# A change to a kernel

A Trainium2 kernel in raw Bass. Each change is traced through the code before it is run; then its result is given, and at the end why.

## The inputs

From the reference program:

~~~python
kernel_name = 'mk_adaln_ffn_d1_seqx_r8_98e348'
~~~

The reference program's inputs, by name, type and shape:

~~~text
x: float32 [128, 32, 256]
itok_B_1_198: int32 [128]
L0_cond_weights: float32 [200, 32, 32]
L0_ffn_gate_w: float32 [32, 256]
L0_ffn_gate_bias: float32 [32]
L0_ffn_fc1_w: float32 [128, 256]
L0_ffn_fc2_w: float32 [256, 128]
L0_ffn_w1: float32 [32, 128, 128]
L0_ffn_w2: float32 [32, 128, 128]
L0_ffn_shared_up_w: float32 [512, 256]
L0_ffn_shared_down_w: float32 [256, 512]
~~~

## The kernel

This version passes the check below. Parts that the changes do not touch are left out, as marked.

~~~python
from contextlib import ExitStack
import concourse.bass as bass
from concourse import mybir
B, C, H = 128, 32, 256
STATES = 200
EXPERTS, LAT, INTER = 32, 128, 128
GROUPS, TOP_GROUPS, TOP_K = 4, 2, 8
GROUP_SIZE = EXPERTS // GROUPS
SHARED = 512
ROUTED_SCALE = 2.5
P = 128
TOKENS = B * C
PASSES = 2
PASS_TOKENS = TOKENS // PASSES
BANK = 512
BLOCKS = PASS_TOKENS // BANK
TILES = PASS_TOKENS // P
BT = TILES // BLOCKS
BATCH_TILE = P // C
HALVES = H // P
TILES_OF_BANK = BANK // H
UNIT = 2 * BANK
SHARED_CHUNKS = SHARED // P
SHARED_UNITS = BLOCKS * 2
TOKEN_HALVES = PASS_TOKENS // UNIT
EXPERT_UNITS = EXPERTS * TOKEN_HALVES
UNITS = SHARED_UNITS + EXPERT_UNITS
W_CHUNK = 4
W_CHUNKS = EXPERTS // W_CHUNK
SMALL_SPLITS = 4
RAW_EXPERTS = 8
RAW_LOADS = EXPERTS // RAW_EXPERTS
ROOT_BEHIND = 3
TRANSPOSE_S_BEHIND = 6
BIG = 1e38
TAKEN = -3e38
TINY = 1e-30
DMA = 16
# ... lines 39 to 43 left out
SMALL = GATE0 + HALVES * P
def adaln_ffn(nc, x, cond, cond_w, gate_w, gate_b, fc1_w, fc2_w, w1, w2, up_w, down_w, out):
    f32, f32r, i32 = mybir.dt.float32, mybir.dt.float32r, mybir.dt.int32
    ALU, ACT, AX = mybir.AluOpType, mybir.ActivationFunctionType, mybir.AxisListType
    x_rows = x.rearrange("b c h -> (b c) h").rearrange("(n p) h -> p n h", p=P)
    out_rows = out.rearrange("b c h -> (b c) h").rearrange("(n p) h -> p n h", p=P)
    cond_dram = nc.dram_tensor("cond_dram", (B, C, C), f32).ap()
    s_dram = nc.dram_tensor("s_dram", (EXPERTS, PASS_TOKENS), f32).ap()
    with ExitStack() as ctx:
        def sb(name, shape, dt=f32):
            return ctx.enter_context(nc.sbuf_tensor(name, shape, dt))
        def sem(name):
            return ctx.enter_context(nc.semaphore(name))
        def sems(name, n):
            return [sem(f"{name}{i}") for i in range(n)]
        x_in = sb("x_in", [P, TILES, H])
        x_res = sb("x_res", [P, TILES, H])
        cond_bd = sb("cond_bd", [P, TILES, P])
        cond_sb = sb("cond_sb", [B, 1], i32)
        xc_hi = sb("xc_hi", [P, HALVES, PASS_TOKENS], f32r)
        xc_lo = sb("xc_lo", [P, HALVES, PASS_TOKENS], f32r)
        lat_hi = sb("lat_hi", [P, PASS_TOKENS], f32r)
        lat_lo = sb("lat_lo", [P, PASS_TOKENS], f32r)
        small_hi = sb("small_hi", [P, SMALL], f32r)
        small_lo = sb("small_lo", [P, SMALL], f32r)
        experts_w = sb("experts_w", [P, 2, EXPERTS, P])
        w1_ring = sb("w1_ring", [P, 2, 2, P], f32r)
        w2_ring = sb("w2_ring", [P, 2, 2, P], f32r)
        unsplit = sb("unsplit", [P, 2, 2, P])
        scale_ring = sb("scale_ring", [P, 4, UNIT])
        scaled = sb("scaled", [P, 2, UNIT])
        act_full = sb("act_full", [P, 2, UNIT])
        act_hi = sb("act_hi", [P, 2, UNIT], f32r)
        act_lo = sb("act_lo", [P, 2, UNIT], f32r)
        s_t = sb("s_t", [P, BANK])
# ... lines 79 to 82 left out
        before = sb("before", [P, GROUPS, GROUPS])
        scores, biased, work, masked, left, cw, root, s_tok = (
            scale_ring[:, n // 2, (n % 2) * BANK:(n % 2 + 1) * BANK].rearrange("q (n e) -> q n e", e=EXPERTS)
            for n in range(8))
        top8 = sb("top8", [P, TILES, 8])
        first = sb("first", [P, TILES, GROUPS])
        count = sb("count", [P, TILES, GROUPS])
        second = sb("second", [P, TILES, GROUPS])
        group_score = sb("group_score", [P, TILES, GROUPS])
        group_gt = sb("group_gt", [P, TILES, GROUPS, GROUPS])
        group_eq = sb("group_eq", [P, TILES, GROUPS, GROUPS])
        total = sb("total", [P, TILES])
        raw_up = scaled[:, 0, :].rearrange("p (k h) -> p k h", h=H)
        raw_down = scaled[:, 1, :].rearrange("p (a m) -> p a m", m=SHARED)
        raw_fc1 = act_full[:, 0, 0:H]
        raw_fc2 = act_full[:, 0, H:2 * H].rearrange("p (a l) -> p a l", l=LAT)
        raw_gate = act_full[0:EXPERTS, 0, 2 * H:3 * H]
        scores_t = act_full[:, 1, 0:BANK]
        cond_rows = scale_ring[:, 3, :]
        h_banks = ctx.enter_context(nc.psum_tensor("h_banks", [P, 2, UNIT], f32))
        y_banks = ctx.enter_context(nc.psum_tensor("y_banks", [P, 2, UNIT], f32))
        def per_half(t):
            return t.rearrange("q (a e) -> q a e", a=HALVES)
        def routed_banks(p, q):
            return (h_banks if p == PASSES - 1 and q < 2 else y_banks)[:, q % 2, :]
        gate_banks = per_half(y_banks[:, 0, 2 * H:2 * H + HALVES * EXPERTS])
        def gate_columns(weights):
            return per_half(weights[:, GATE0:SMALL])[:, :, 0:EXPERTS]
        x_loaded = sems("x_loaded", BLOCKS)
        cond_idx_loaded = sem("cond_idx_loaded")
        bias_loaded = sem("bias_loaded")
        up_loaded = sem("up_loaded")
        down_loaded = sem("down_loaded")
        small_loaded = sem("small_loaded")
        raw_loaded = sems("raw_loaded", RAW_LOADS)
        cond_gathered = sem("cond_gathered")
        cond_stored = sem("cond_stored")
        cond_loaded = sem("cond_loaded")
        s_stored = sem("s_stored")
        scale_loaded = sems("scale_loaded", 4)
        out_stored = sems("out_stored", BLOCKS)
        const_step = sem("const_step")
        consts_ready = sem("consts_ready")
        cond_zeroed = sem("cond_zeroed")
        gate_zeroed = sem("gate_zeroed")
        split_step = sem("split_step")
        w1_split = sem("w1_split")
        w2_split = sem("w2_split")
        wt_ready = sem("wt_ready")
        experts_transposed = sem("experts_transposed")
        xc_ready = sem("xc_ready")
        logits_ready = sem("logits_ready")
        lat_ready = sem("lat_ready")
        h_ready = sem("h_ready")
        down_done = sem("down_done")
        scores_transposed = sem("scores_transposed")
        s_t_ready = sem("s_t_ready")
        experts_done = sem("experts_done")
        fc2_done = sem("fc2_done")
        table_loaded = sem("table_loaded")
        wt_hi = sem("wt_hi")
        experts_copied = sem("experts_copied")
        xc_hi_ready = sem("xc_hi_ready")
        lat_hi_ready = sem("lat_hi_ready")
        scores_t_ready = sem("scores_t_ready")
        scores_ready = sem("scores_ready")
        root_ready = sem("root_ready")
        relu_ready = sem("relu_ready")
# ... lines 151 to 164 left out
        routed_added = sem("routed_added")
        block = ctx.enter_context(nc.Block())
        def three(w_hi, w_lo, v_hi, v_lo):
            return ((w_hi, v_hi), (w_lo, v_hi), (w_hi, v_lo))
        @block.sync
        def _(sp):
            sp.dma_start(cond_sb[:, :], cond.rearrange("(b a) -> b a", a=1)).then_inc(cond_idx_loaded, DMA)
            sp.dma_start(raw_up, up_w.rearrange("(k p) h -> p k h", p=P)).then_inc(up_loaded, DMA)
            sp.dma_start(raw_down, down_w.rearrange("(a p) m -> p a m", p=P)).then_inc(down_loaded, DMA)
            sp.dma_start(raw_fc1, fc1_w).then_inc(small_loaded, DMA)
            sp.dma_start(raw_fc2, fc2_w.rearrange("(a p) l -> p a l", p=P)).then_inc(small_loaded, DMA)
            sp.dma_start(raw_gate, gate_w).then_inc(small_loaded, DMA)
            def load_x(p, b):
                sp.dma_start(x_in[:, BT * b:BT * (b + 1), :],
                             x_rows[:, p * TILES + BT * b:p * TILES + BT * (b + 1), :]).then_inc(x_loaded[b], DMA)
            def load_cond(p):
                for j in range(BATCH_TILE):
                    sp.dma_start(
                        cond_bd[C * j:C * (j + 1), :, C * j:C * (j + 1)],
                        cond_dram[p * TILES * BATCH_TILE:(p + 1) * TILES * BATCH_TILE]
                        .rearrange("(g j) c d -> j c g d", j=BATCH_TILE)[j],
                    ).then_inc(cond_loaded, DMA)
            sp.wait_ge(cond_gathered, DMA)
            sp.dma_start(cond_dram.rearrange("b c d -> b (c d)"), cond_rows).then_inc(cond_stored, DMA)
            load_x(0, 0)
            sp.wait_ge(cond_zeroed, 1)
            sp.wait_ge(cond_stored, DMA)
            load_cond(0)
            for b in range(1, BLOCKS):
                load_x(0, b)
            for c in range(RAW_LOADS):
                experts = slice(c * RAW_EXPERTS, (c + 1) * RAW_EXPERTS)
                for w, src in enumerate((w1, w2)):
                    sp.dma_start(experts_w[:, w, experts, :], src[experts].rearrange("e p i -> p e i"))\
                        .then_inc(raw_loaded[c], DMA)
            def load_scale(slot, e, half):
                src = s_dram[bass.ds(e, 1), half * UNIT:(half + 1) * UNIT]
                sp.dma_start(scale_ring[:, slot, :], src.to_broadcast([P, UNIT]))\
                    .then_inc(scale_loaded[slot], DMA)
            for p in range(PASSES):
                sp.wait_ge(s_t_copied, p + 1)
                for j in range(BT):
                    sp.dma_start(
                        s_dram.rearrange("e (b j t) -> j e b t", b=BLOCKS, j=BT)[j],
                        s_t[EXPERTS * j:EXPERTS * (j + 1), :].rearrange("e (b t) -> e b t", b=BLOCKS),
                    ).then_inc(s_stored, DMA)
                sp.wait_ge(s_stored, (p + 1) * BT * DMA)
                for slot in range(4):
                    load_scale(slot, slot // 2, slot % 2)
                if p + 1 < PASSES:
                    sp.wait_ge(xc_ready, (p + 1) * BLOCKS)
                    load_cond(p + 1)
                    for b in range(BLOCKS):
                        sp.wait_ge(shared_added, p * BLOCKS + b + 1)
                        load_x(p + 1, b)
                with sp.Fori(0, EXPERTS // 2 - 1) as i:
                    for slot in range(4):
                        sp.wait_ge(scaled_ready, 4 * i + (p * EXPERT_UNITS + slot + 1))
                        load_scale(slot, 2 * i + (slot // 2 + 2), slot % 2)
                for q in range(BLOCKS):
                    sp.wait_ge(routed_added, p * BLOCKS + q + 1)
                    sp.dma_start(out_rows[:, p * TILES + BT * q:p * TILES + BT * (q + 1), :],
                                 x_res[:, BT * q:BT * (q + 1), :]).then_inc(out_stored[q], DMA)
            for q in range(BLOCKS):
                sp.wait_ge(out_stored[q], PASSES * DMA)
        @block.gpsimd
        def _(pool):
            pool.memset(zero[:, :], 0.0).then_inc(const_step, 1)
            pool.memset(ident[:, :], 0.0).then_inc(const_step, 1)
            pool.memset(before[:, :, :], 0.0).then_inc(const_step, 1)
            pool.wait_ge(const_step, 3)
            pool.affine_select(out=ident[:, :], in_=ident[:, :], compare_op=ALU.not_equal, fill=1.0, base=0,
                               pattern=[[-1, P]], channel_multiplier=1).then_inc(consts_ready, 1)
            pool.wait_ge(cond_idx_loaded, DMA)
            pool.indirect_dma_start(
                cond_rows, None, cond_w.rearrange("s c d -> s (c d)"),
                bass.IndirectOffsetOnAxis(ap=cond_sb[:, 0:1], axis=0)).then_inc(cond_gathered, DMA)
            pool.dma_start(bias_sb[:, :], gate_b.rearrange("(a e) -> a e", a=1).to_broadcast([P, EXPERTS]))\
                .then_inc(bias_loaded, DMA)
            pool.affine_select(out=before[:, :, :], in_=before[:, :, :], compare_op=ALU.is_ge, fill=1.0, base=0,
                               pattern=[[-1, GROUPS], [1, GROUPS]], channel_multiplier=0).then_inc(consts_ready, 1)
            pool.memset(cond_bd[:, :, :], 0.0).then_inc(cond_zeroed, 1)
            pool.memset(small_hi[:, GATE0:SMALL].bitcast(f32), 0.0).then_inc(gate_zeroed, 1)
            pool.memset(small_lo[:, GATE0:SMALL].bitcast(f32), 0.0).then_inc(gate_zeroed, 1)
            def split(p, w, slot, e):
                ring, ready = ((w1_ring, w1_split), (w2_ring, w2_split))[w]
                source = experts_w[:, w, bass.ds(e, 1), :].rearrange("q a i -> q (a i)")
                pool.tensor_copy(unsplit[:, slot, w, :], source).then_inc(split_step, 1)
                pool.tensor_copy(ring[:, slot, 0, :], source).then_inc(split_step, 1)
                pool.wait_ge(split_step, 4 * e + (p * 4 * EXPERTS + 2 * w + 2))
                pool.tensor_tensor(ring[:, slot, 1, :], unsplit[:, slot, w, :], ring[:, slot, 0, :].bitcast(f32),
                                   ALU.subtract)\
                    .then_inc(ready, 1)
            for p in range(PASSES):
                if p == 0:
                    pool.wait_ge(experts_copied, 2 * W_CHUNKS)
                else:
                    pool.wait_ge(experts_done, p * EXPERT_UNITS)
                for slot in range(2):
                    for w in range(2):
                        split(p, w, slot, slot)
                with pool.Fori(0, EXPERTS // 2 - 1) as i:
                    for k in range(2):
                        pool.wait_ge(h_ready, 4 * i + (p * UNITS + SHARED_UNITS + 2 * k + 2))
                        split(p, 0, k, 2 * i + (k + 2))
                        pool.wait_ge(experts_done, 4 * i + (p * EXPERT_UNITS + 2 * k + 2))
                        split(p, 1, k, 2 * i + (k + 2))
        @block.tensor
        def _(pe):
            def transpose_chunk(jobs):
                for dst, src, n in jobs:
                    last = pe.transpose(dst, src, ident[0:n, 0:n])
                last.then_inc(wt_ready, 1)
# ... lines 278 to 283 left out
            transpose_chunk([(h_banks[:, 1, k * H + a * P:k * H + (a + 1) * P],
                              raw_down[:, a, k * P:(k + 1) * P], P)
                             for k in range(SHARED_CHUNKS) for a in range(HALVES)])
            pe.wait_ge(small_loaded, 3 * DMA)
            transpose_chunk([(y_banks[:, 0, a * LAT:(a + 1) * LAT], raw_fc1[:, a * P:(a + 1) * P], P)
                             for a in range(HALVES)]
                            + [(y_banks[:, 0, H + a * P:H + (a + 1) * P], raw_fc2[:, a, :], P)
                               for a in range(HALVES)]
                            + [(y_banks[:, 0, 2 * H + a * EXPERTS:2 * H + (a + 1) * EXPERTS],
                                raw_gate[:, a * P:(a + 1) * P], EXPERTS) for a in range(HALVES)])
            def transpose_experts(n):
                c, w = divmod(n, 2)
                if n % (2 * RAW_EXPERTS // W_CHUNK) == 0:
                    pe.wait_ge(raw_loaded[c * W_CHUNK // RAW_EXPERTS], 2 * DMA)
                if n == 0:
                    pe.wait_ge(scores_ready, 1)
                if n >= 2:
                    pe.wait_ge(experts_copied, n - 1)
                for e in range(W_CHUNK):
                    last = pe.transpose(y_banks[:, 1, (n % 2) * BANK + e * P:(n % 2) * BANK + (e + 1) * P],
                                        experts_w[:, w, c * W_CHUNK + e, :], ident[:, :])
                last.then_inc(experts_transposed, 1)
            def project(p, b):
                pe.wait_ge(x_loaded[b], (p + 1) * DMA)
                pe.wait_ge(cond_loaded, (p + 1) * (BATCH_TILE * DMA))
                if b >= 2:
                    pe.wait_ge(xc_hi_ready, p * BLOCKS + b - 1)
# ... lines 311 to 314 left out
                else:
                    pe.wait_ge(scaled_ready, p * EXPERT_UNITS - 1 + b)
                for a in range(HALVES):
                    for g in range(BT):
# ... lines 319 to 346 left out
            def shared_up(p, u):
# ... lines 348 to 351 left out
                else:
                    pe.wait_ge(relu_ready, p * SHARED_UNITS + u - 1)
                for m in range(2):
                    k = 2 * (u % 2) + m
# ... lines 356 to 358 left out
                    for n, (w, v) in enumerate(terms):
                        last = pe.matmul(h_banks[:, u % 2, m * BANK:(m + 1) * BANK], w, v,
                                         start=n == 0, stop=n == len(terms) - 1)
                last.then_inc(h_ready, 1)
            def shared_down(p, u):
                b, slot = divmod(u, 2)
                pe.wait_ge(act_hi_ready, p * UNITS + u + 1)
                pe.wait_ge(act_lo_ready, p * UNITS + u + 1)
                if u == 0:
                    pe.wait_ge(lat_hi_ready, p * BLOCKS + 3)
# ... lines 369 to 371 left out
                for j in range(BT):
                    terms = []
                    for m in range(2):
                        k = 2 * slot + m
                        cols = slice(m * BANK + j * P, m * BANK + (j + 1) * P)
                        terms += three(act_hi[:, slot, cols], act_lo[:, slot, cols],
                                       *(w[:, DOWN0 + k * H:DOWN0 + (k + 1) * H] for w in (small_hi, small_lo)))
                    for n, (v, w) in enumerate(terms):
                        last = pe.matmul(y_banks[:, 0, j * H:(j + 1) * H], v, w,
                                         start=slot == 0 and j % TILES_OF_BANK == 0 and n == 0,
                                         stop=slot == 1 and j % TILES_OF_BANK == TILES_OF_BANK - 1
                                         and n == len(terms) - 1)
                last.then_inc(down_done, 1)
            def transpose_scores(p):
                pe.wait_ge(lat_hi_ready, (p + 1) * BLOCKS)
                pe.wait_ge(lat_lo_ready, (p + 1) * BLOCKS)
                pe.wait_ge(scores_t_ready, (p + 1) * BLOCKS)
                for j in range(BT):
                    last = pe.transpose(y_banks[:, 1, j * P:(j + 1) * P], scores_t[:, j * P:(j + 1) * P], ident[:, :])
                last.then_inc(scores_transposed, 1)
            def transpose_s(p):
                pe.wait_ge(experts_copied, 2 * W_CHUNKS)
                pe.wait_ge(s_ready, p + 1)
                for b in range(BLOCKS):
                    last = pe.transpose(y_banks[:, 1, BANK + b * P:BANK + (b + 1) * P],
                                        s_tok[:, BT * b:BT * (b + 1), :].rearrange("t j e -> t (j e)"), ident[:, :])
                last.then_inc(s_t_ready, 1)
            def transpose_pair(p, k):
                if p == 0 and k < W_CHUNKS:
                    transpose_experts(2 * k)
                    transpose_experts(2 * k + 1)
            def expert_up(slot, half, split_experts):
                if half == 0:
                    pe.wait_ge(w1_split, split_experts)
                for m in range(2):
                    cols = slice(half * UNIT + m * BANK, half * UNIT + (m + 1) * BANK)
                    terms = three(w1_ring[:, slot, 0], w1_ring[:, slot, 1], lat_hi[:, cols], lat_lo[:, cols])
                    for n, (w, v) in enumerate(terms):
                        last = pe.matmul(h_banks[:, half, m * BANK:(m + 1) * BANK], w, v, start=n == 0, stop=n == 2)
                last.then_inc(h_ready, 1)
            def expert_down(slot, half, split_experts, unit, first_expert=False, last_expert=False):
                if half == 0:
                    pe.wait_ge(w2_split, split_experts)
                pe.wait_ge(act_hi_ready, unit + 1)
                terms = three(w2_ring[:, slot, 0], w2_ring[:, slot, 1], act_hi[:, half, :], act_lo[:, half, :])
                for n, (w, v) in enumerate(terms):
                    if n == 2:
                        pe.wait_ge(act_lo_ready, unit + 1)
                    for m in range(2):
                        last = pe.matmul(y_banks[:, half, m * BANK:(m + 1) * BANK], w, v[:, m * BANK:(m + 1) * BANK],
                                         start=first_expert and n == 0, stop=last_expert and n == 2)
                last.then_inc(experts_done, 1)
            def up_and_down(p, e, k, first=False):
                unit = 2 * e + (p * UNITS + SHARED_UNITS + 2 * k)
                for half in range(TOKEN_HALVES):
                    pe.wait_ge(scaled_ready, 2 * e + (p * EXPERT_UNITS + 2 * k + half + 1))
                    expert_up((k + 1) % 2, half, e + (p * EXPERTS + k + 2))
                    if first:
                        pe.wait_ge(shared_added, (p + 1) * BLOCKS)
                        pe.wait_ge(s_t_copied, p + 1)
                    expert_down(k % 2, half, e + (p * EXPERTS + k + 1), unit + half, first_expert=first)
            def fc2(p, q):
                pe.wait_ge(y_hi_ready, p * BLOCKS + q + 1)
                pe.wait_ge(y_lo_ready, p * BLOCKS + q + 1)
                if p == PASSES - 1 and q < 2:
                    pe.wait_ge(scaled_ready, (p + 1) * EXPERT_UNITS - 1 + q)
                else:
                    pe.wait_ge(y_lo_ready, p * BLOCKS + 2 * (q % 2) + 2)
                    if p < PASSES - 1 and q >= 2:
                        pe.wait_ge(routed_added, p * BLOCKS + q - 1)
                for j in range(BT):
# ... lines 443 to 450 left out
            for p in range(PASSES):
# ... lines 452 to 481 left out
                for half in range(TOKEN_HALVES):
                    pe.wait_ge(relu_ready, (p + 1) * SHARED_UNITS - 1 + half)
                    expert_up(0, half, p * EXPERTS + 1)
                shared_down(p, SHARED_UNITS - 2)
# ... lines 486 to 497 left out
        def _(act):
            def round_chunk(c, dst, src):
                act.wait_ge(wt_ready, c + 1)
                act.activation(dst, src, ACT.Copy).then_inc(wt_hi, 1)
            act.wait_ge(const_step, 1)
            act.activation(table_load[:, :], zero[:, :], ACT.Sigmoid).then_inc(table_loaded, 1)
# ... lines 504 to 506 left out
            act.wait_ge(gate_zeroed, 2)
            act.activation(gate_columns(small_hi), gate_banks, ACT.Copy).then_inc(wt_hi, 1)
            def round_projection(p, b):
                act.wait_ge(xc_ready, p * BLOCKS + b + 1)
                act.activation(xc_hi[:, :, b * BANK:(b + 1) * BANK],
                               h_banks[:, b % 2, :].rearrange("q (a t) -> q a t", a=HALVES), ACT.Copy)\
                    .then_inc(xc_hi_ready, 1)
            def score_and_round_latent(p, b):
                act.wait_ge(logits_ready, p * BLOCKS + b + 1)
                act.activation(scores_t[b * EXPERTS:(b + 1) * EXPERTS, :], y_banks[0:EXPERTS, b % 2, BANK:2 * BANK],
                               ACT.Sigmoid).then_inc(scores_t_ready, 1)
                act.wait_ge(lat_ready, p * BLOCKS + b + 1)
                act.activation(lat_hi[:, b * BANK:(b + 1) * BANK], y_banks[:, b % 2, 0:BANK], ACT.Copy)\
                    .then_inc(lat_hi_ready, 1)
            def copy_experts(n):
                c, w = divmod(n, 2)
                act.wait_ge(experts_transposed, n + 1)
                act.activation(experts_w[:, w, c * W_CHUNK:(c + 1) * W_CHUNK, :].rearrange("q e i -> q (e i)"),
                               y_banks[:, 1, (n % 2) * BANK:(n % 2 + 1) * BANK], ACT.Copy).then_inc(experts_copied, 1)
            def relu_shared(p, u):
                act.wait_ge(h_ready, p * UNITS + u + 1)
                if p > 0 or u >= 2:
                    act.wait_ge(act_full_ready, p * UNITS + u - 1)
                act.activation(scaled[:, u % 2, :], h_banks[:, u % 2, :], ACT.Relu).then_inc(relu_ready, 1)
            def square_shared(p, u):
                act.wait_ge(relu_ready, p * SHARED_UNITS + u + 1)
                if u >= 2:
                    act.wait_ge(down_done, p * SHARED_UNITS + u - 1)
                elif p > 0:
                    act.wait_ge(fc2_done, p * BLOCKS)
                act.activation(act_hi[:, u % 2, :], scaled[:, u % 2, :], ACT.Square).then_inc(act_hi_ready, 1)
                if p > 0 or u >= 2:
                    act.wait_ge(act_lo_ready, p * UNITS + u - 1)
                act.activation(act_full[:, u % 2, :], scaled[:, u % 2, :], ACT.Square).then_inc(act_full_ready, 1)
            def square(p, half, e):
                act.wait_ge(scaled_ready, 2 * e + (p * EXPERT_UNITS + half + 1))
                act.activation(act_hi[:, half, :], scaled[:, half, :], ACT.Square).then_inc(act_hi_ready, 1)
                act.wait_ge(act_lo_ready, 2 * e + (p * UNITS + SHARED_UNITS + half - 1))
                act.activation(act_full[:, half, :], scaled[:, half, :], ACT.Square).then_inc(act_full_ready, 1)
            def round_output(p, q):
                act.wait_ge(experts_done, (p + 1) * EXPERT_UNITS - 1 + q // 2)
                cols = slice((q % 2) * BANK, (q % 2 + 1) * BANK)
                act.activation(act_hi[:, q // 2, cols], y_banks[:, q // 2, cols], ACT.Copy).then_inc(y_hi_ready, 1)
            def copy_pair(p, k):
                if p == 0 and k < W_CHUNKS:
                    copy_experts(2 * k)
                    copy_experts(2 * k + 1)
            for p in range(PASSES):
                for b in range(BLOCKS):
                    if p > 0 and b in (0, 1):
                        round_projection(p, b)
                        round_output(p - 1, 2 * b)
                        round_output(p - 1, 2 * b + 1)
                    else:
                        round_projection(p, b)
                    if p == 0 and b >= 2:
                        score_and_round_latent(p, b - 2)
                for b in range(2 if p == 0 else 0, BLOCKS):
                    score_and_round_latent(p, b)
                relu_shared(p, 0)
                act.wait_ge(scores_transposed, p + 1)
                act.activation(scores.rearrange("q (b j) e -> q b j e", b=BLOCKS),
                               y_banks[:, 1, 0:BANK].rearrange("q (j b e) -> q b j e", j=BT, b=BLOCKS), ACT.Copy)\
                    .then_inc(scores_ready, 1)
                square_shared(p, 0)
# ... lines 572 to 575 left out
                copy_pair(p, 1)
                for u in range(2, SHARED_UNITS - 1):
                    copy_pair(p, 2 * u - 2)
                    square_shared(p, u)
# ... lines 580 to 582 left out
                    if u == TRANSPOSE_S_BEHIND - 1:
                        act.wait_ge(s_t_ready, p + 1)
                        if p > 0:
                            act.wait_ge(s_stored, p * (BT * DMA))
                        act.activation(s_t[:, :], y_banks[:, 1, BANK:2 * BANK], ACT.Copy).then_inc(s_t_copied, 1)
                    relu_shared(p, u + 1)
                    copy_pair(p, 2 * u - 1)
                square_shared(p, SHARED_UNITS - 1)
                for half in range(TOKEN_HALVES):
                    act.wait_ge(down_done, (p + 1) * SHARED_UNITS - 1 + half)
                    square(p, half, 0)
                with act.Fori(1, EXPERTS) as e:
                    for half in range(TOKEN_HALVES):
                        act.wait_ge(experts_done, 2 * e + (p * EXPERT_UNITS + half - 1))
                        square(p, half, e)
            for q in range(BLOCKS):
                round_output(PASSES - 1, q)
        @block.vector
        def _(dve):
            def rest_of_chunk(c, dst, src, hi):
                dve.wait_ge(wt_hi, c + 1)
                dve.tensor_tensor(dst, src, hi.bitcast(f32), ALU.subtract).then_inc(wt_lo, 1)
            rest_of_chunk(0, small_lo[:, UP0:DOWN0], h_banks[:, 0, :], small_hi[:, UP0:DOWN0])
            rest_of_chunk(1, small_lo[:, DOWN0:FC1_0], h_banks[:, 1, :], small_hi[:, DOWN0:FC1_0])
# ... lines 607 to 609 left out
            def rest_of_projection(p, b):
                dve.wait_ge(xc_hi_ready, p * BLOCKS + b + 1)
                cols = slice(b * BANK, (b + 1) * BANK)
                dve.tensor_tensor(xc_lo[:, :, cols], h_banks[:, b % 2, :].rearrange("q (a t) -> q a t", a=HALVES),
                                  xc_hi[:, :, cols].bitcast(f32), ALU.subtract).then_inc(xc_lo_ready, 1)
            def rest_of_latent(p, b):
                dve.wait_ge(lat_hi_ready, p * BLOCKS + b + 1)
                cols = slice(b * BANK, (b + 1) * BANK)
                dve.tensor_tensor(lat_lo[:, cols], y_banks[:, b % 2, 0:BANK], lat_hi[:, cols].bitcast(f32),
                                  ALU.subtract).then_inc(lat_lo_ready, 1)
            def relu_and_scale(half, scale_slot, loads, unit):
                dve.wait_ge(h_ready, unit + 1)
                dve.wait_ge(scale_loaded[scale_slot], loads * DMA)
                dve.wait_ge(act_full_ready, unit - 1)
                dve.scalar_tensor_tensor(scaled[:, half, :], h_banks[:, half, :], 0.0, scale_ring[:, scale_slot, :],
                                         ALU.max, ALU.mult).then_inc(scaled_ready, 1)
            def rest(slot, unit):
                dve.wait_ge(act_hi_ready, unit + 1)
                dve.wait_ge(act_full_ready, unit + 1)
                dve.tensor_tensor(act_lo[:, slot, :], act_full[:, slot, :], act_hi[:, slot, :].bitcast(f32),
                                  ALU.subtract).then_inc(act_lo_ready, 1)
            def add_shared(p, b):
                dve.wait_ge(down_done, p * SHARED_UNITS + 2 * (b + 1))
                if p > 0:
                    dve.wait_ge(out_stored[b], p * DMA)
                tiles = slice(BT * b, BT * (b + 1))
                dve.tensor_tensor(x_res[:, tiles, :], y_banks[:, 0, :].rearrange("q (j h) -> q j h", h=H),
                                  x_in[:, tiles, :], ALU.add).then_inc(shared_added, 1)
            def rest_of_output(p, q):
                dve.wait_ge(y_hi_ready, p * BLOCKS + q + 1)
                cols = slice((q % 2) * BANK, (q % 2 + 1) * BANK)
                dve.tensor_tensor(act_lo[:, q // 2, cols], y_banks[:, q // 2, cols],
                                  act_hi[:, q // 2, cols].bitcast(f32), ALU.subtract).then_inc(y_lo_ready, 1)
            def add_routed(p, q):
                dve.wait_ge(fc2_done, p * BLOCKS + q + 1)
                tiles = slice(BT * q, BT * (q + 1))
                dve.tensor_tensor(x_res[:, tiles, :], routed_banks(p, q).rearrange("q (j h) -> q j h", h=H),
                                  x_res[:, tiles, :], ALU.add).then_inc(routed_added, 1)
            steps = [0]
            def step(instruction):
                instruction.then_inc(gate_step, 1)
                steps[0] += 1
            def steps_done():
                dve.wait_ge(gate_step, steps[0])
            def grouped(t):
                return t[:, :, :].rearrange("q n (g k) -> q (n g) k", g=GROUPS)
            def per_group(t):
                return t[:, :, :].rearrange("q n g -> q (n g)")
            def over_group(t):
                return per_group(t).unsqueeze(2).to_broadcast([P, TILES * GROUPS, GROUP_SIZE])
            def group_scores(p):
                if p == 0:
                    dve.wait_ge(cond_stored, DMA)
                dve.wait_ge(scores_ready, p + 1)
                step(dve.tensor_tensor(biased, scores,
                                       bias_sb[:, :].unsqueeze(1).to_broadcast([P, TILES, EXPERTS]), ALU.add))
                steps_done()
                step(dve.tensor_reduce(per_group(first), grouped(biased), AX.X, ALU.max))
                steps_done()
                rest(0, p * UNITS)
                step(dve.tensor_tensor(grouped(work), grouped(biased), over_group(first), ALU.is_equal))
                steps_done()
                step(dve.tensor_reduce(per_group(count), grouped(work), AX.X, ALU.add))
                step(dve.scalar_tensor_tensor(grouped(left), grouped(work), -BIG, grouped(biased), ALU.mult, ALU.add))
                steps_done()
                step(dve.tensor_reduce(per_group(second), grouped(left), AX.X, ALU.max))
                step(dve.tensor_scalar(per_group(count), per_group(count), 1.5, -BIG, ALU.is_lt, ALU.mult))
                steps_done()
                step(dve.tensor_tensor(per_group(count), per_group(count), per_group(first), ALU.add))
                steps_done()
                step(dve.tensor_tensor(per_group(second), per_group(second), per_group(count), ALU.max))
                steps_done()
                step(dve.tensor_tensor(per_group(group_score), per_group(first), per_group(second), ALU.add))
                steps_done()
            def pick_groups():
                full = [P, TILES, GROUPS, GROUPS]
                other = group_score[:, :, :].unsqueeze(2).to_broadcast(full)
                own = group_score[:, :, :].unsqueeze(3).to_broadcast(full)
# ... lines 688 to 703 left out
            def largest():
                for n in range(TILES):
                    step(dve.max(top8[:, n, :], masked[:, n, :]))
            def mark():
                for n in range(TILES):
                    step(dve.match_replace(left[:, n, :], top8[:, n, :], masked[:, n, :], TAKEN))
            def combine_weights():
# ... lines 711 to 720 left out
                steps_done()
                dve.tensor_scalar(masked, cw, TINY, None, ALU.max).then_inc(cw_ready, 1)
            def root_of_weights(p):
                dve.wait_ge(root_ready, p + 1)
                step(dve.reciprocal(left, root))
                steps_done()
                step(dve.tensor_tensor(left, left, cw, ALU.mult))
                steps_done()
                step(dve.scalar_tensor_tensor(left, left, 0.25, root, ALU.mult, ALU.add))
                steps_done()
                dve.scalar_tensor_tensor(s_tok, cw, 0.0, left,
                                         ALU.is_gt, ALU.mult).then_inc(s_ready, 1)
# ... lines 733 to 797 left out
def kernel(x, itok_B_1_198, L0_cond_weights, L0_ffn_gate_w, L0_ffn_gate_bias, L0_ffn_fc1_w, L0_ffn_fc2_w,
# ... lines 799 to 807 left out
    for name, value in given.items():
        a = np.ascontiguousarray(value)
        arrays[f"in_{name}"] = a
        args[name] = nc.dram_tensor(f"in_{name}", a.shape, mybir.dt.from_np(a.dtype), kind="ExternalInput").ap()
    out = nc.dram_tensor("out_x", (B, C, H), mybir.dt.float32, kind="ExternalOutput").ap()
# ... lines 813 to 816 left out
~~~

## The check

Each version is built for the chip and then run in the instruction-level simulator with its race detector on. The run must end, and the outputs must be finite and agree with the reference within bounds. A version can fail by a data race, a semaphore race, a deadlock, NaN or inf, wrong values, a read of memory that it has not written, or a refusal by the build. The simulator fills memory that was never written with NaN and refuses most reads of bytes that still belong to an earlier tile. The race detector takes semaphore waits and drains, with what follows from them, as order. Queue order serves between TensorE's matmuls and transposes, except in the row-tile case below; on another engine it does not order a compute instruction's write after an earlier compute instruction's read, whatever the distance. It also counts as data races, when nothing orders them, two engines on one PSUM bank and 32-partition quadrant, reads included; two matmuls from different row tiles of one tiling mode into one bank and quadrant; and two Pool instructions in which different Q7 cores both read or both write the same 16 partitions, the cores being counted from each operand's start partition. A wait on an engine's compute instruction covers its earlier compute instructions. Most reads of SBUF or PSUM bytes last written under another tensor's name are refused, padding included.

## Change 1, to the kernel above

~~~diff
--- before.py
+++ after.py
@@ -14,6 +14,7 @@
 PASS_TOKENS = TOKENS // PASSES
 BANK = 512
 BLOCKS = PASS_TOKENS // BANK
+PASS_BATCHES = B // PASSES
 TILES = PASS_TOKENS // P
 BT = TILES // BLOCKS
 BATCH_TILE = P // C
@@ -59,7 +60,7 @@
         x_in = sb("x_in", [P, TILES, H])
         x_res = sb("x_res", [P, TILES, H])
         cond_bd = sb("cond_bd", [P, TILES, P])
-        cond_sb = sb("cond_sb", [B, 1], i32)
+        cond_sb = sb("cond_sb", [PASS_BATCHES, PASSES], i32)
         xc_hi = sb("xc_hi", [P, HALVES, PASS_TOKENS], f32r)
         xc_lo = sb("xc_lo", [P, HALVES, PASS_TOKENS], f32r)
         lat_hi = sb("lat_hi", [P, PASS_TOKENS], f32r)
@@ -69,7 +70,6 @@
         experts_w = sb("experts_w", [P, 2, EXPERTS, P])
         w1_ring = sb("w1_ring", [P, 2, 2, P], f32r)
         w2_ring = sb("w2_ring", [P, 2, 2, P], f32r)
-        unsplit = sb("unsplit", [P, 2, 2, P])
         scale_ring = sb("scale_ring", [P, 4, UNIT])
         scaled = sb("scaled", [P, 2, UNIT])
         act_full = sb("act_full", [P, 2, UNIT])
@@ -98,7 +98,7 @@
         raw_fc2 = act_full[:, 0, H:2 * H].rearrange("p (a l) -> p a l", l=LAT)
         raw_gate = act_full[0:EXPERTS, 0, 2 * H:3 * H]
         scores_t = act_full[:, 1, 0:BANK]
-        cond_rows = scale_ring[:, 3, :]
+        cond_rows = scale_ring[0:PASS_BATCHES, 2:4, :]
         h_banks = ctx.enter_context(nc.psum_tensor("h_banks", [P, 2, UNIT], f32))
         y_banks = ctx.enter_context(nc.psum_tensor("y_banks", [P, 2, UNIT], f32))
         def per_half(t):
@@ -115,8 +115,8 @@
         down_loaded = sem("down_loaded")
         small_loaded = sem("small_loaded")
         raw_loaded = sems("raw_loaded", RAW_LOADS)
-        cond_gathered = sem("cond_gathered")
-        cond_stored = sem("cond_stored")
+        cond_gathered = sems("cond_gathered", PASSES)
+        cond_stored = sems("cond_stored", PASSES)
         cond_loaded = sem("cond_loaded")
         s_stored = sem("s_stored")
         scale_loaded = sems("scale_loaded", 4)
@@ -125,9 +125,8 @@
         consts_ready = sem("consts_ready")
         cond_zeroed = sem("cond_zeroed")
         gate_zeroed = sem("gate_zeroed")
-        split_step = sem("split_step")
-        w1_split = sem("w1_split")
-        w2_split = sem("w2_split")
+        w1_lo = sem("w1_lo")
+        w2_lo = sem("w2_lo")
         wt_ready = sem("wt_ready")
         experts_transposed = sem("experts_transposed")
         xc_ready = sem("xc_ready")
@@ -141,6 +140,8 @@
         fc2_done = sem("fc2_done")
         table_loaded = sem("table_loaded")
         wt_hi = sem("wt_hi")
+        w1_hi = sem("w1_hi")
+        w2_hi = sem("w2_hi")
         experts_copied = sem("experts_copied")
         xc_hi_ready = sem("xc_hi_ready")
         lat_hi_ready = sem("lat_hi_ready")
@@ -168,12 +169,9 @@
             return ((w_hi, v_hi), (w_lo, v_hi), (w_hi, v_lo))
         @block.sync
         def _(sp):
-            sp.dma_start(cond_sb[:, :], cond.rearrange("(b a) -> b a", a=1)).then_inc(cond_idx_loaded, DMA)
+            sp.dma_start(cond_sb[:, :], cond.rearrange("(p b) -> b p", p=PASSES)).then_inc(cond_idx_loaded, DMA)
             sp.dma_start(raw_up, up_w.rearrange("(k p) h -> p k h", p=P)).then_inc(up_loaded, DMA)
             sp.dma_start(raw_down, down_w.rearrange("(a p) m -> p a m", p=P)).then_inc(down_loaded, DMA)
-            sp.dma_start(raw_fc1, fc1_w).then_inc(small_loaded, DMA)
-            sp.dma_start(raw_fc2, fc2_w.rearrange("(a p) l -> p a l", p=P)).then_inc(small_loaded, DMA)
-            sp.dma_start(raw_gate, gate_w).then_inc(small_loaded, DMA)
             def load_x(p, b):
                 sp.dma_start(x_in[:, BT * b:BT * (b + 1), :],
                              x_rows[:, p * TILES + BT * b:p * TILES + BT * (b + 1), :]).then_inc(x_loaded[b], DMA)
@@ -181,17 +179,26 @@
                 for j in range(BATCH_TILE):
                     sp.dma_start(
                         cond_bd[C * j:C * (j + 1), :, C * j:C * (j + 1)],
-                        cond_dram[p * TILES * BATCH_TILE:(p + 1) * TILES * BATCH_TILE]
+                        cond_dram[p * PASS_BATCHES:(p + 1) * PASS_BATCHES]
                         .rearrange("(g j) c d -> j c g d", j=BATCH_TILE)[j],
                     ).then_inc(cond_loaded, DMA)
-            sp.wait_ge(cond_gathered, DMA)
-            sp.dma_start(cond_dram.rearrange("b c d -> b (c d)"), cond_rows).then_inc(cond_stored, DMA)
+            def store_cond(p):
+                sp.wait_ge(cond_gathered[p], DMA)
+                sp.dma_start(cond_dram[p * PASS_BATCHES:(p + 1) * PASS_BATCHES].rearrange("b c d -> b (c d)"),
+                             cond_rows[:, p, :])\
+                    .then_inc(cond_stored[p], DMA)
+            store_cond(0)
+            sp.dma_start(raw_fc1, fc1_w).then_inc(small_loaded, DMA)
+            sp.dma_start(raw_fc2, fc2_w.rearrange("(a p) l -> p a l", p=P)).then_inc(small_loaded, DMA)
+            sp.dma_start(raw_gate, gate_w).then_inc(small_loaded, DMA)
             load_x(0, 0)
             sp.wait_ge(cond_zeroed, 1)
-            sp.wait_ge(cond_stored, DMA)
+            sp.wait_ge(cond_stored[0], DMA)
             load_cond(0)
             for b in range(1, BLOCKS):
                 load_x(0, b)
+            for p in range(1, PASSES):
+                store_cond(p)
             for c in range(RAW_LOADS):
                 experts = slice(c * RAW_EXPERTS, (c + 1) * RAW_EXPERTS)
                 for w, src in enumerate((w1, w2)):
@@ -212,6 +219,7 @@
                 for slot in range(4):
                     load_scale(slot, slot // 2, slot % 2)
                 if p + 1 < PASSES:
+                    sp.wait_ge(cond_stored[p + 1], DMA)
                     sp.wait_ge(xc_ready, (p + 1) * BLOCKS)
                     load_cond(p + 1)
                     for b in range(BLOCKS):
@@ -236,9 +244,10 @@
             pool.affine_select(out=ident[:, :], in_=ident[:, :], compare_op=ALU.not_equal, fill=1.0, base=0,
                                pattern=[[-1, P]], channel_multiplier=1).then_inc(consts_ready, 1)
             pool.wait_ge(cond_idx_loaded, DMA)
-            pool.indirect_dma_start(
-                cond_rows, None, cond_w.rearrange("s c d -> s (c d)"),
-                bass.IndirectOffsetOnAxis(ap=cond_sb[:, 0:1], axis=0)).then_inc(cond_gathered, DMA)
+            for p in range(PASSES):
+                pool.indirect_dma_start(
+                    cond_rows[:, p, :], None, cond_w.rearrange("s c d -> s (c d)"),
+                    bass.IndirectOffsetOnAxis(ap=cond_sb[:, p:p + 1], axis=0)).then_inc(cond_gathered[p], DMA)
             pool.dma_start(bias_sb[:, :], gate_b.rearrange("(a e) -> a e", a=1).to_broadcast([P, EXPERTS]))\
                 .then_inc(bias_loaded, DMA)
             pool.affine_select(out=before[:, :, :], in_=before[:, :, :], compare_op=ALU.is_ge, fill=1.0, base=0,
@@ -246,29 +255,20 @@
             pool.memset(cond_bd[:, :, :], 0.0).then_inc(cond_zeroed, 1)
             pool.memset(small_hi[:, GATE0:SMALL].bitcast(f32), 0.0).then_inc(gate_zeroed, 1)
             pool.memset(small_lo[:, GATE0:SMALL].bitcast(f32), 0.0).then_inc(gate_zeroed, 1)
-            def split(p, w, slot, e):
-                ring, ready = ((w1_ring, w1_split), (w2_ring, w2_split))[w]
-                source = experts_w[:, w, bass.ds(e, 1), :].rearrange("q a i -> q (a i)")
-                pool.tensor_copy(unsplit[:, slot, w, :], source).then_inc(split_step, 1)
-                pool.tensor_copy(ring[:, slot, 0, :], source).then_inc(split_step, 1)
-                pool.wait_ge(split_step, 4 * e + (p * 4 * EXPERTS + 2 * w + 2))
-                pool.tensor_tensor(ring[:, slot, 1, :], unsplit[:, slot, w, :], ring[:, slot, 0, :].bitcast(f32),
-                                   ALU.subtract)\
-                    .then_inc(ready, 1)
+            def rest_of_weight(p, w, slot, e):
+                ring, hi_ready, lo_ready = ((w1_ring, w1_hi, w1_lo), (w2_ring, w2_hi, w2_lo))[w]
+                pool.wait_ge(hi_ready, e + (p * EXPERTS + 1))
+                pool.tensor_tensor(ring[:, slot, 1, :], experts_w[:, w, bass.ds(e, 1), :].rearrange("q a i -> q (a i)"),
+                                   ring[:, slot, 0, :].bitcast(f32), ALU.subtract).then_inc(lo_ready, 1)
             for p in range(PASSES):
-                if p == 0:
-                    pool.wait_ge(experts_copied, 2 * W_CHUNKS)
-                else:
-                    pool.wait_ge(experts_done, p * EXPERT_UNITS)
-                for slot in range(2):
-                    for w in range(2):
-                        split(p, w, slot, slot)
+                rest_of_weight(p, 0, 0, 0)
+                rest_of_weight(p, 1, 0, 0)
+                rest_of_weight(p, 0, 1, 1)
                 with pool.Fori(0, EXPERTS // 2 - 1) as i:
                     for k in range(2):
-                        pool.wait_ge(h_ready, 4 * i + (p * UNITS + SHARED_UNITS + 2 * k + 2))
-                        split(p, 0, k, 2 * i + (k + 2))
-                        pool.wait_ge(experts_done, 4 * i + (p * EXPERT_UNITS + 2 * k + 2))
-                        split(p, 1, k, 2 * i + (k + 2))
+                        rest_of_weight(p, 0, k, 2 * i + (k + 2))
+                        rest_of_weight(p, 1, 1 - k, 2 * i + (k + 1))
+                rest_of_weight(p, 1, 1, EXPERTS - 1)
         @block.tensor
         def _(pe):
             def transpose_chunk(jobs):
@@ -402,7 +402,7 @@
                     transpose_experts(2 * k + 1)
             def expert_up(slot, half, split_experts):
                 if half == 0:
-                    pe.wait_ge(w1_split, split_experts)
+                    pe.wait_ge(w1_lo, split_experts)
                 for m in range(2):
                     cols = slice(half * UNIT + m * BANK, half * UNIT + (m + 1) * BANK)
                     terms = three(w1_ring[:, slot, 0], w1_ring[:, slot, 1], lat_hi[:, cols], lat_lo[:, cols])
@@ -411,7 +411,7 @@
                 last.then_inc(h_ready, 1)
             def expert_down(slot, half, split_experts, unit, first_expert=False, last_expert=False):
                 if half == 0:
-                    pe.wait_ge(w2_split, split_experts)
+                    pe.wait_ge(w2_lo, split_experts)
                 pe.wait_ge(act_hi_ready, unit + 1)
                 terms = three(w2_ring[:, slot, 0], w2_ring[:, slot, 1], act_hi[:, half, :], act_lo[:, half, :])
                 for n, (w, v) in enumerate(terms):
@@ -547,6 +547,10 @@
                 act.wait_ge(experts_done, (p + 1) * EXPERT_UNITS - 1 + q // 2)
                 cols = slice((q % 2) * BANK, (q % 2 + 1) * BANK)
                 act.activation(act_hi[:, q // 2, cols], y_banks[:, q // 2, cols], ACT.Copy).then_inc(y_hi_ready, 1)
+            def round_weight(w, slot, e):
+                ring, ready = ((w1_ring, w1_hi), (w2_ring, w2_hi))[w]
+                act.activation(ring[:, slot, 0, :], experts_w[:, w, bass.ds(e, 1), :].rearrange("q a i -> q (a i)"),
+                               ACT.Copy).then_inc(ready, 1)
             def copy_pair(p, k):
                 if p == 0 and k < W_CHUNKS:
                     copy_experts(2 * k)
@@ -587,14 +591,32 @@
                         act.activation(s_t[:, :], y_banks[:, 1, BANK:2 * BANK], ACT.Copy).then_inc(s_t_copied, 1)
                     relu_shared(p, u + 1)
                     copy_pair(p, 2 * u - 1)
+                    if u == SHARED_UNITS - 3:
+                        act.wait_ge(experts_copied, 2 * W_CHUNKS)
+                        if p > 0:
+                            act.wait_ge(experts_done, p * EXPERT_UNITS)
+                        round_weight(0, 0, 0)
+                        round_weight(1, 0, 0)
+                        round_weight(0, 1, 1)
                 square_shared(p, SHARED_UNITS - 1)
                 for half in range(TOKEN_HALVES):
                     act.wait_ge(down_done, (p + 1) * SHARED_UNITS - 1 + half)
                     square(p, half, 0)
-                with act.Fori(1, EXPERTS) as e:
+                round_weight(0, 0, 2)
+                round_weight(1, 1, 1)
+                def square_expert(p, e, odd):
                     for half in range(TOKEN_HALVES):
                         act.wait_ge(experts_done, 2 * e + (p * EXPERT_UNITS + half - 1))
                         square(p, half, e)
+                    if not (isinstance(e, int) and e + 2 >= EXPERTS):
+                        round_weight(0, odd, e + 2)
+                    if not (isinstance(e, int) and e + 1 >= EXPERTS):
+                        round_weight(1, 1 - odd, e + 1)
+                with act.Fori(0, EXPERTS // 2 - 2) as i:
+                    square_expert(p, 2 * i + 1, 1)
+                    square_expert(p, 2 * i + 2, 0)
+                for e in range(EXPERTS - 3, EXPERTS):
+                    square_expert(p, e, e % 2)
             for q in range(BLOCKS):
                 round_output(PASSES - 1, q)
         @block.vector
@@ -659,7 +681,8 @@
                 return per_group(t).unsqueeze(2).to_broadcast([P, TILES * GROUPS, GROUP_SIZE])
             def group_scores(p):
                 if p == 0:
-                    dve.wait_ge(cond_stored, DMA)
+                    for stored in cond_stored:
+                        dve.wait_ge(stored, DMA)
                 dve.wait_ge(scores_ready, p + 1)
                 step(dve.tensor_tensor(biased, scores,
                                        bias_sb[:, :].unsqueeze(1).to_broadcast([P, TILES, EXPERTS]), ALU.add))
~~~

### Trace

1. Inventory, in diff order.
   - `PASS_BATCHES` = 64. `cond_sb` becomes [64, 2]. `unsplit` is removed (2 KiB per partition freed).
   - `cond_rows` moves from slot 3 on 128 partitions to slots 2 and 3 of `scale_ring` on partitions 0-63.
   - `cond_gathered` and `cond_stored` become lists of two. `w1_lo`, `w2_lo`, `w1_hi`, `w2_hi` replace `split_step`, `w1_split`, `w2_split`.
   - SP: strided index load, `store_cond(p)`, the three small loads moved later, and a new wait before `load_cond(p + 1)`.
   - Pool: two gathers. `split` becomes `rest_of_weight`, with waits on `experts_copied`, `experts_done`, `h_ready` and `split_step` removed.
   - PE: `w1_lo` and `w2_lo` waits.
   - ACT: `round_weight`, three calls at u == 5, two after expert 0, the rest inside `square_expert`. The loop is split into 14 trips plus experts 29-31.
   - DVE: waits on both `cond_stored`.

2. Index load. `cond.rearrange("(p b) -> b p", p=PASSES)` gives [64, 2], where element (b, p) is cond[64p + b]. The destination is the whole of `cond_sb`. The last dim is strided, so by the Trainium skill's DMA page this is one descriptor per element: 128, far below 65,535 per engine. It is slow but legal. Gather p uses column p, so its row b is batch 64p + b.

3. Gather and store. Each gathered row is C*C = 1024 floats, and `cond_rows[:, p, :]` is [64, 1024]. `store_cond(p)` waits `cond_gathered[p]` >= 16, and each semaphore has a single DMA, so no other increment can meet the wait. It writes `cond_dram[64p:64p+64]`. `load_cond(0)` reads rows 0-63 after `cond_stored[0]`; the second store touches rows 64-127. `load_cond(1)` now waits `cond_stored[1]`, and the old bound p * TILES * BATCH_TILE = 16 * 4 * p = 64p is unchanged.

4. Does anything overwrite slots 2 and 3 before the stores have read them? Views: n = 0, 1 in slot 0 (`scores`, `biased`), n = 2, 3 in slot 1, `left` and `cw` in slot 2, `root` and `s_tok` in slot 3. ACT writes `scores` in slot 0 only. The DVE steps of `group_scores(0)`, `left` included, follow waits on both stores. The scale loads follow `s_t_copied`, which descends from `s_ready` and so from those DVE steps. The fill of `root` is left out; its input `masked` is produced by DVE after the waits. This closes.

5. Small loads behind `store_cond(0)`: SP waits for gather 0, which waits only on `cond_idx_loaded` (SP's first DMA) and `const_step`. Neither depends on the small loads, so no cycle. PE still waits `small_loaded` >= 48.

6. Is `experts_w` final when ACT and Pool first read it? `copy_pair` indices for u = 2..4 reach 2u - 1 = 7, the last pair under `k < W_CHUNKS` = 8. At u = 5 = SHARED_UNITS - 3, all 16 copies are issued and `act.wait_ge(experts_copied, 16)` proves them complete. PE only issues what those copies already consumed, so this cannot hang. Pool waits `w1_hi` >= 1, incremented by an ACT instruction after that wait, so the removed Pool wait is carried through.

7. Do orders and counts match? ACT w1: 0, 1, 2, then e + 2 for e = 1..29, giving 3..31: 32 increments. ACT w2: 0, 1, then e + 1 for e = 1..30, giving 2..31: 32. The loop covers i = 0..13, e = 1..28, then 29, 30, 31. At e = 30 w1 is skipped (32 >= 32) and w2 31 is done; at 31 both are skipped. Pool: w1 0, w2 0, w1 1. Trip 0: w1 2 slot 0, w2 1 slot 1, w1 3 slot 1, w2 2 slot 0. Trip 14: w1 30, w2 29, w1 31, w2 30; finally w2 31. Its wait is e + 32p + 1, the exact ordinal. Slots are e mod 2 everywhere: middle e = 15 rounds w1 17 into slot 1 and w2 16 into slot 0.

8. Can ACT overwrite the w1 hi half too early? w1 e + 2 shares its slot with expert e. `square(p, 1, e)` first waits `scaled_ready` >= 2e + 64p + 2. The DVE instruction behind that count waited `h_ready` for unit (e, 1), the last `expert_up` matmul of e. That matmul followed `w1_lo` for e, so Pool's read of the hi half is also finished. For w1 2 the same holds with `scaled_ready` 2. No race.

9. And w2? w2 e + 1 shares a slot with e - 1. ACT waits `experts_done` >= 2e + 64p + 0 at half 1, meaning both downs of e - 1 are done. w2 1 uses slot 1, whose last user is in the previous pass; the p > 0 wait `experts_done` >= 64 at u = 5 covers it.

10. Pool writes the lo halves without its own PE wait. Its `hi_ready` wait for e follows ACT's waits of steps 8 and 9, so PE's reads of lo for e - 2, and Pool's own earlier write to that slot, are ordered. For pass 1, `w1_hi` >= 33 carries `experts_done` >= 64.

11. Deadlock search. `expert_up` of expert 0 needs `w1_lo` 1, and expert 1 needs 2; both come from roundings at u = 5. Half 0 of expert 0 needs `relu_ready` 7, from `relu_shared(p, 6)` just before them. `expert_up` of 2 needs w1 2, after square 0, whose inputs (`down_done` 7 and 8, scaled units 0 and 1) come from PE work earlier in order. In general, up(e + 1) needs the rounding in ACT trip e - 1, gated by scaled (e - 1, 1) and `experts_done` 2(e - 1); down(e) needs w2 e from the same trip. PE has issued down(e - 2) and up(e - 1) before. For e = 16, trip 15 needs `experts_done` 30, reached before PE asks for w1 17. ACT never waits on `w1_lo` or `w2_lo` directly, and what it does wait for PE has issued before, so no cycle closes.

12. Operands. ACT reads f32 SBUF at a dynamic expert and writes f32r, as for `act_hi`; Pool's subtract has both inputs and its output in SBUF, all starting at partition 0, 128 elements each. `e` as expression 2 * i + 1 gives e + 2 = 2i + 3, at most 29 + 1 = 30 in the loop; bounds hold. `isinstance(e, int)` keeps the expression out of comparisons. The Copy result is the rounded value, and Pool subtracts that same stored value from the original, so hi + lo holds the weight as before. PSUM is not touched by the new instructions.

13. Left-out parts (the tail of `tensor`, `root` on ACT) are used only through printed helpers or unchanged lines. The riskiest new access is ACT's hi write to `w1_ring[:, odd, 0]`; it is closed by `act.wait_ge(scaled_ready, 2 * e + (p * EXPERT_UNITS + half + 1))` at half 1. Remaining doubt is the builder's view of the strided 4-byte index load and dynamic slices on ACT. The forecast is a pass.

Verdict before the run: it passes the check (chance of passing: 88 in 100).

### Result

The version was refused by the build.

~~~text
ValueError: Your last dimension for in_cond ap.ap=[[1, 64], [64, 2]] isn't contiguous! This results in O(n) DMAs for 1 element each. Fix or silence with `dma_start(..., allow_slow_non_contiguous=True)` or `with nc.allow_non_contiguous_dma(reason=...)`, which add [1, 1] padding
  line 836, in kernel: adaln_ffn(nc, **args, out=out)
  line 170, in adaln_ffn: @block.sync
  line 172, in _: sp.dma_start(cond_sb[:, :], cond.rearrange("(p b) -> b p", p=PASSES)).then_inc(cond_idx_loaded, DMA)
~~~

## Trying a fix

The build refuses SP's index load. The message gives the source `in_cond` the pattern [[1, 64], [64, 2]]: `cond.rearrange("(p b) -> b p", p=PASSES)` puts b outermost with step 1, count 64, and p last with step 64, count 2. The last dimension must be contiguous, and change 1 made it strided when it gave `cond_sb` two columns. Step 2 of the trace saw one descriptor per element but called that legal. A repair must still put cond[64p + b] at row b, column p. One DMA per pass does this, with source [[1, 64], [1, 1]], the form of the old load. Two loads raise `cond_idx_loaded` to 32, so Pool's wait must ask for both. Allowing the slow pattern would only silence the refusal.

~~~diff
--- before.py
+++ after.py
@@ -170,5 +170,8 @@
         @block.sync
         def _(sp):
-            sp.dma_start(cond_sb[:, :], cond.rearrange("(p b) -> b p", p=PASSES)).then_inc(cond_idx_loaded, DMA)
+            for p in range(PASSES):
+                sp.dma_start(cond_sb[:, p:p + 1],
+                             cond[p * PASS_BATCHES:(p + 1) * PASS_BATCHES].rearrange("(b a) -> b a", a=1))\
+                    .then_inc(cond_idx_loaded, DMA)
             sp.dma_start(raw_up, up_w.rearrange("(k p) h -> p k h", p=P)).then_inc(up_loaded, DMA)
             sp.dma_start(raw_down, down_w.rearrange("(a p) m -> p a m", p=P)).then_inc(down_loaded, DMA)
@@ -244,5 +247,5 @@
             pool.affine_select(out=ident[:, :], in_=ident[:, :], compare_op=ALU.not_equal, fill=1.0, base=0,
                                pattern=[[-1, P]], channel_multiplier=1).then_inc(consts_ready, 1)
-            pool.wait_ge(cond_idx_loaded, DMA)
+            pool.wait_ge(cond_idx_loaded, PASSES * DMA)
             for p in range(PASSES):
                 pool.indirect_dma_start(
~~~

Each source now ends in a dimension of one element, as in the version that passed, and the two destinations are separate columns of `cond_sb`. The wait for 32 counts every increment, so both gathers follow both loads. The new risk is small. The larger one is what the refusal hid: an index column with a row step of two elements in the gather, dynamic slices in ACT's `round_weight`, and the rewritten orders between ACT, Pool and PE, which have not run yet. Chance of passing: 83 in 100.

The patched version passed the check.

The run confirms that per-pass loads remove the refusal and that the gathers and orders behind it satisfy the check; the patched version was not run on a chip. The patch removes the pattern that the builder refuses and keeps both gathers. It does not remove what the message warns of: the two loads together still move 128 single elements, one per row. Their last dimension of size 1 is written by hand, while the message says that the allowance adds [1, 1] padding. So in the number of one-element transfers the patch gains nothing over the allowance, though its sources now step through `cond` by 1. Waiting for `PASSES * DMA` holds gather 0 until both index loads have landed, so its possible overlap with the second load is given up. One semaphore per load, waited before its own gather, would keep that overlap.

## Why change 1 failed

The deciding rule is the builder's and comes from the message: in raw Bass, as here, `dma_start` refuses a non-contiguous last dimension unless the call or its context carries an explicit allowance, and none is printed here. The Trainium skill's DMA page gives the background, that such a dimension should be rearranged. Before the change, the load's source was [[1, 128], [1, 1]], a contiguous run of `cond`.

On a chip. The build refuses this version, so no program exists and nothing reaches a chip.

The trace in hindsight. Step 2 went wrong. It derived the right pattern, "element (b, p) is cond[64p + b]", named the last dimension as strided, and closed with "It is slow but legal". The count was compared with the limit of 65,535 per engine, which bounds descriptors and does not show that the builder accepts the pattern.

The printed code carried the clue. The replaced line appended a dimension of size 1 through `a=1`, and the `gate_b` load puts its dimension of size 1 in front of a contiguous `e`, while the changed line put a stepped dimension in last place and passed no allowance. Setting those source patterns side by side isolates the changed one.

Step 12 listed operands without returning to this DMA. Step 13 named "the builder's view of the strided 4-byte index load" as a remaining doubt and still forecast a pass. The build stopped at this line, so the orders of steps 3 to 11 were first run in the patched version, which passed the check.

To carry over. When a change rearranges a DMA's DRAM source, write out its [step, count] pairs and check that the last one with more than one element is contiguous, or that the call or its context carries the builder's explicit allowance. A contiguous source satisfied the builder here but does not by itself reduce the number of one-element transfers. A descriptor count under the hardware limit does not answer that question.
